# A change to a kernel

A Trainium2 kernel in raw Bass. Each change is traced through the code before it is run; then its result is given, and at the end why.

## The inputs

From the reference program:

~~~python
kernel_name = 'mk_conv_preact_d2_conv_nchw256_f6e5a5'
~~~

The reference program's inputs, by name, type and shape:

~~~text
x: float32 [1, 256, 96, 96]
L0_conv_Wq: float32 [256, 256]
L0_conv_bq: float32 [256]
L0_conv_Wk: float32 [256, 256]
L0_conv_bk: float32 [256]
L0_conv_Wv: float32 [256, 256]
L0_conv_bv: float32 [256]
L1_conv_Wc: float32 [256, 256]
L1_conv_bc: float32 [256]
L1_conv_Woff: float32 [4, 2, 256]
L1_conv_boff: float32 [4, 2]
L1_conv_Wwt: float32 [4, 256]
L1_conv_bwt: float32 [4]
~~~

## The kernel

This version passes the check below. Parts that the changes do not touch are left out, as marked.

~~~python
from contextlib import ExitStack
import numpy as np
import concourse.bass as bass
from concourse import mybir
F32 = mybir.dt.float32
BF16 = mybir.dt.bfloat16
F32R = mybir.dt.float32r
U32 = mybir.dt.uint32
ALU = mybir.AluOpType
ACT = mybir.ActivationFunctionType
AX_X = mybir.AxisListType.X
ds = bass.ds
# ... lines 13 to 51 left out
def shape_constants():
# ... lines 53 to 62 left out
    assert n <= ROWS
# ... lines 64 to 95 left out
def build(nc, x, WqT, bq, WvT, bv, WpT, bp, out):
# ... lines 97 to 101 left out
    with ExitStack() as ctx:
        def sb(name, shape, dt=F32):
            return ctx.enter_context(nc.sbuf_tensor(name, shape, dt))
        def sem(name):
            return ctx.enter_context(nc.semaphore(name))
# ... lines 107 to 115 left out
        def link(eng, ins):
            linked[0] += 1
            ins.then_inc(link_sem, 1)
            eng.wait_ge(link_sem, linked[0])
# ... lines 120 to 132 left out
        with ExitStack() as c0:
# ... lines 134 to 143 left out
            with ExitStack() as c1:
# ... lines 145 to 193 left out
                assert NCH - PRE_CHUNKS == CB * FOURS
                with nc.Block(no_gpsimd_drain=True) as block:
# ... lines 196 to 218 left out
                    def _(dve):
# ... lines 220 to 237 left out
                        link(dve, V.tensor_copy(column("mg"), ps[:, 7, 0:2]))
                        link(dve, V.tensor_tensor(column("d"), mv[:, 0, :], column("mg"), ALU.subtract))
                        link(dve, V.tensor_tensor(column("mean"), column("d"), column("d"), ALU.mult))
# ... lines 241 to 244 left out
                        link(dve, V.reciprocal(column("rstd"), column("std")))
# ... lines 246 to 254 left out
                        for t in range(CB):
# ... lines 256 to 262 left out
                            if t == 0:
                                dve.wait_ge(bq_landed, 16 * 8)
                                link(dve, V.tensor_copy(wq[:, 0, :, :], wq_in))
                                link(dve, V.tensor_tensor(wq[:, 1, :, :], wq_in, wq[:, 0, :, :].bitcast(F32), ALU.subtract))
# ... lines 267 to 269 left out
                            link(dve, V.tensor_reduce(column("mx_")[:, one], mxs[:, t, :], AX_X, ALU.max))
                            link(dve, V.tensor_reduce(column("mn")[:, one], mns[:, t, :], AX_X, ALU.min))
                            link(dve, V.tensor_tensor(column("ptp")[:, one], column("mx_")[:, one], column("mn")[:, one],
                                                      ALU.subtract))
                            link(dve, V.reciprocal(column("rp")[:, one], column("ptp")[:, one]))
                            link(dve, V.tensor_scalar(column("sc")[:, one], column("rp")[:, one],
                                                      LEVELS * (1 + 2.0 ** -22), None, ALU.mult))
                            link(dve, V.tensor_scalar(column("less_mn")[:, one], column("mn")[:, one], -1.0, None, ALU.mult))
                            dve.sem_inc(scale_ready, 1)
                        dve.sem_inc(u_ready, 2)
# ... lines 280 to 298 left out
                    def _(pool):
                        G = nc.gpsimd
                        done = [0]
                        def chain(ins):
                            done[0] += 1
                            ins.then_inc(bias_step, 1)
                            pool.wait_ge(bias_step, done[0])
                        pool.wait_ge(bq_landed, 16 * 8)
                        pool.wait_ge(cst_ready, 4)
                        chain(G.tensor_copy(bqp[0], bq3[:, :]))
                        chain(G.tensor_tensor(bq_rest, bq3[:, :], bqp[0], ALU.subtract))
                        chain(G.tensor_copy(bqp[1], bq_rest))
                        chain(G.tensor_tensor(bq_rest, bq_rest, bqp[1], ALU.subtract))
                        chain(G.tensor_copy(bqp[2], bq_rest))
                        for i in range(3):
                            o = bq_row if i else bq_sum
                            chain(G.tensor_scalar(o, bqp[i], column("eye3")[0:3, i:i + 1], 0.0, ALU.mult, ALU.add))
                            if i:
                                chain(G.tensor_tensor(bq_sum if i == 1 else bqs[0:3, :], bq_sum, bq_row, ALU.add))
                        for t in range(CB):
                            pool.wait_ge(scale_ready, t + 1)
                            with pool.Fori(0, NQ // 2) as j:
                                for u in range(2):
# ... lines 322 to 324 left out
                                    pool.sem_inc(a_seen, 1)
# ... lines 326 to 370 left out
                    def _(pe):
# ... lines 372 to 386 left out
                        pe.sem_inc(v_free, 2)
                        pe.sem_inc(transposed, 2)
                        pe.sem_inc(qt_free, 2)
# ... lines 390 to 438 left out
            with ExitStack() as c2:
# ... lines 440 to 485 left out
                with nc.Block(no_gpsimd_drain=True) as block:
# ... lines 487 to 490 left out
                    def _(dve):
# ... lines 492 to 495 left out
                        link(dve, V.tensor_copy(stack[:, :, :], sums))
# ... lines 497 to 499 left out
                        dve.sem_inc(q_free, 2)
# ... lines 501 to 540 left out
                        for t in range(1, 3):
# ... lines 542 to 545 left out
                            link(dve, V.tensor_tensor(m_f[:, :, 0:cut], so_far[:, :, 0:cut], third[t][:, :, BLOCKS - cut:BLOCKS],
                                                      ALU.max))
                        link(dve, V.tensor_copy(m_p[:, :, 0, :], m_f[:, :, :]))
                        link(dve, V.tensor_tensor(m_r[:, :, :], m_f[:, :, :], m_p[:, :, 0, :], ALU.subtract))
                        link(dve, V.tensor_copy(m_p[:, :, 1, :], m_r[:, :, :]))
                        link(dve, V.tensor_tensor(m_f[:, :, :], m_r[:, :, :], m_p[:, :, 1, :], ALU.subtract))
# ... lines 552 to 555 left out
                    def _(act):
                        S = nc.scalar
                        act.sem_inc(sq_ready, 2)
                        for cb in range(CB):
                            act.sem_inc(low_ready[cb], 2)
                        act.sem_inc(s2_ready, 2)
# ... lines 562 to 586 left out
                    def _(pool):
# ... lines 588 to 592 left out
                        def step(j, u, ahead=True):
                            if ahead:
                                pool.wait_ge(ri_ready, j * 4 + (2 * u + 2))
                                pool.sem_inc(syn_seen, 1)
                                load(j + 1, u)
                            pool.wait_ge(high_ready, j * 4 + (2 * u + 1))
                            pool.sem_inc(high_seen, 1)
# ... lines 600 to 607 left out
                    def _(pe):
# ... lines 609 to 625 left out
                        pe.sem_inc(q_ready, 2)
# ... lines 627 to 667 left out
                                m.then_inc(m_turned, 1)
            with ExitStack() as c3:
                def sb3(name, shape, dt=F32):
                    return c3.enter_context(nc.sbuf_tensor(name, shape, dt))
                SLOTS = 3
                x1_ring = [sb3(f"x1_ring{i}", [P, CB, CHUNK]) for i in range(SLOTS)]
                stage = [[sb3(f"stage{i}{h}", [P, 2, C]) for h in range(2)] for i in range(SLOTS)]
                stats = sb3("stats1", [P, CB, NCH, 6])
                mask_psum = sem("mask_psum")
                y_ready = sem("y_ready")
                y_seen = sem("y_seen")
                x1_ready = sem("x1_ready")
                stats1_done = sem("stats1_done")
                x1_turned = sem("x1_turned")
                x1_kept = sem("x1_kept")
                stage_ready = sem("stage_ready")
                zeros_ready = sem("zeros_ready")
                stored = [sem(f"stored{i}") for i in range(SLOTS)]
                edges_stored = sem("edges_stored")
                X_ROUNDS = NCH // SLOTS
                ROUNDS = NT // SLOTS
                AHEAD = 3
                MOST = (AHEAD - 1) * SLOTS
                QUAD = 4 * C
                FLOWS, LOGITS = slice(C, C + 2 * HEADS), slice(C + 2 * HEADS, NPROJ)
                SKIP = float(2 ** 20)
                ON_DVE = [(k, q) for k in range(HEADS) for q in range(3 if k < 2 else 2)]
                ON_PE = [(k, q) for k in range(HEADS) for q in range(4) if (k, q) not in ON_DVE]
                ND, NP = len(ON_DVE), len(ON_PE)
                weights = sb3("weights", [P, NT, HEADS, 4])
                wsum = sb3("wsum", [P, NT])
                index = sb3("index", [P, NT, HEADS])
                wps = sb3("wps", [P, CB, NPROJ])
                nmr_wide = sb3("nmr_wide", [P, CB, P])
                ones_row = sb3("ones_row", [P, P])
                bias_row = sb3("bias_row", [1, NPROJ])
                bias = sb3("bias", [P, NPROJ])
                grid = sb3("grid", [P, NT, 2 * HEADS])
                x_group = sb3("x_group", [P, CB, SLOTS * P])
                zeros = x_group[0:W, 0, 0:C]
                logit = sb3("logit", [P, MOST, HEADS])
                pos = sb3("pos", [P, MOST, 2 * HEADS])
                low = sb3("low", [P, MOST, 2 * HEADS])
                base = sb3("base", [P, MOST, 2 * HEADS])
                off = sb3("off", [P, MOST, 2 * HEADS])
                far = sb3("far", [P, MOST, 2 * HEADS])
                tent = [sb3(f"tent{i}", [P, MOST, 2 * HEADS]) for i in range(2)]
                row = sb3("row", [P, MOST, HEADS])
                top = sb3("top", [P, MOST])
                expo = sb3("expo", [P, MOST, HEADS])
                total = sb3("total", [P, MOST])
                share = sb3("share", [P, MOST])
                wy = [sb3(f"wy{i}", [P, MOST, HEADS]) for i in range(2)]
                used = [0]
                def from_v(*shape):
                    n = int(np.prod(shape))
                    a = v[:, :, :].rearrange("p c n -> p (c n)")[:, used[0]:used[0] + n]
                    used[0] += n
                    assert used[0] <= CB * HW
                    return a if len(shape) == 1 else a.rearrange("p (a n) -> p a n", n=shape[1])
                quad = [[from_v(QUAD) for _ in range(HEADS)] for _ in range(SLOTS)]
                idx = [sb3(f"idx{i}", [P, HEADS], U32) for i in range(SLOTS)]
                diag = [[from_v(P) for _ in range(NP)] for _ in range(SLOTS)]
                diag_sum = [from_v(P) for _ in range(SLOTS)]
                acc = [from_v(2, C) for _ in range(SLOTS)]
                sample = [from_v(CB, P) for _ in range(SLOTS)]
                ob = [from_v(CB, P) for _ in range(SLOTS)]
                grid_landed = sem("grid_landed")
                quads_clear = sem("quads_clear")
                mean1_in = sem("mean1_in")
                mean1_out = sem("mean1_out")
                var1_in = sem("var1_in")
                var1_out = sem("var1_out")
                std1_in = sem("std1_in")
                std1_out = sem("std1_out")
                wide_ready = sem("wide_ready")
                wps_ready = sem("wps_ready")
                bias_out = sem("bias_out")
                bias_ready = sem("bias_ready1")
                x_ready = sem("x_ready")
# ... lines 748 to 756 stand in the diff
                expo_out = sem("expo_out")
                weights_ready = sem("weights_ready")
                landed = [[sem(f"landed{i}_{k}") for k in range(HEADS)] for i in range(SLOTS)]
                idx_ready = sem("idx_ready")
                idx_seen = sem("idx_seen")
                added = sem("added")
                diag_ready = sem("diag_ready")
                combined = sem("combined")
                sample_ready = sem("sample_ready")
                projected = sem("projected")
                out_ready = sem("out_ready")
                written = [sem(f"written{i}") for i in range(SLOTS)]
                def rounds(eng, step):
                    step(0, True, True)
                    step(1, True, True)
                    with eng.Fori(2, ROUNDS - AHEAD) as j:
                        step(j, True, True)
                    step(ROUNDS - AHEAD, False, True)
                    for j in range(ROUNDS - AHEAD + 1, ROUNDS):
                        step(j, False, False)
                def corners(E, g, chain):
                    r = slice(0, group_tiles(g)[1])
                    chain(E.tensor_scalar(low[:, r, :], pos[:, r, :], -0.5, 0.0, ALU.add, ALU.max))
                    chain(E.tensor_scalar(base[:, r, :], low[:, r, :], W - 2.0, ROUND, ALU.min, ALU.add))
                    chain(E.tensor_scalar(low[:, r, :], base[:, r, :], 1.0, -ROUND, ALU.mult, ALU.add))
                def distances(E, g, chain):
                    r = slice(0, group_tiles(g)[1])
                    chain(E.tensor_tensor(off[:, r, :], low[:, r, :], pos[:, r, :], ALU.subtract))
                def indices(E, g, chain):
                    t0, n = group_tiles(g)
                    r = slice(0, n)
                    def c(x, i):
                        return x[:, r, :].rearrange("p t (k c) -> p (t k) c", c=2)[:, :, i]
                    chain(E.tensor_scalar(base[:, r, :], off[:, r, :], 1.0, 1.0, ALU.mult, ALU.add))
                    chain(E.tensor_tensor(far[:, r, :], off[:, r, :], base[:, r, :], ALU.mult))
                    rows = row[:, r, :].rearrange("p t k -> p (t k)")
                    chain(E.tensor_scalar(rows, c(low, 1), float(W), float(W), ALU.mult, ALU.add))
                    chain(E.tensor_tensor(rows, rows, c(low, 0), ALU.add))
                    chain(E.tensor_scalar(far[:, r, :], far[:, r, :], 2.0, SKIP, ALU.is_gt, ALU.mult))
                    chain(E.tensor_tensor(rows, rows, c(far, 0), ALU.add))
                    chain(E.tensor_tensor(index[:, ds(t0, n), :].rearrange("p t k -> p (t k)"), rows, c(far, 1), ALU.add))
                def flow_bank(g):
                    return (1, 3)[g] if isinstance(g, int) and g < 2 else 7
                def later(t):
                    return not (isinstance(t, int) and t < SLOTS)
                def group_tiles(g):
                    if isinstance(g, int) and g < 2:
                        return ((0, SLOTS), (SLOTS, MOST))[g]
                    return g * SLOTS + SLOTS, SLOTS
                with nc.Block(no_gpsimd_drain=True) as block:
                    @block.sync
                    def _(sp):
                        sp.dma_start(bias_row[:, :], bp.rearrange("(a n) -> a n", a=1)).then_inc(grid_landed, 16)
                        sp.dma_start(grid[:, :, :], k_["grid"]).then_inc(grid_landed, 16)
                        sp.wait_ge(zeros_ready, 1)
                        sp.dma_start(table[0:W, 0:C], zeros).then_inc(edges_stored, 16)
                        sp.dma_start(table[HW:HW + W, C:2 * C], zeros).then_inc(edges_stored, 16)
                        with sp.Fori(0, X_ROUNDS) as j:
                            for u in range(SLOTS):
                                for h in range(2):
                                    sp.wait_ge(stage_ready, j * (2 * SLOTS) + (2 * u + h + 3))
                                    r = j * (SLOTS * CHUNK) + (u * CHUNK + h * 2 * P)
                                    sp.dma_start(table[ds(r + W, 2 * P), 0:C].rearrange("(a p) c -> p a c", p=P),
                                                 stage[u][h][:, :, :]).then_inc(stored[u], 16)
                                    sp.dma_start(table[ds(r, 2 * P), C:2 * C].rearrange("(a p) c -> p a c", p=P),
                                                 stage[u][h][:, :, :]).then_inc(stored[u], 16)
                        with sp.Fori(0, ROUNDS) as j:
                            for u in range(SLOTS):
                                sp.wait_ge(out_ready, j * SLOTS + (u + 1))
                                sp.dma_start(out_c[:, :, ds(j * (SLOTS * P) + u * P, P)], ob[u][:, :, :]).then_inc(written[u], 16)
                        for u in range(SLOTS):
                            sp.wait_ge(written[u], 16 * ROUNDS)
                    @block.gpsimd
                    def _(pool):
                        nc.gpsimd.memset(zeros, 0.0).then_inc(zeros_ready, 1)
                        with pool.Fori(0, X_ROUNDS) as j:
                            for u in range(SLOTS):
                                pool.wait_ge(y_ready, j * SLOTS + (u + 1))
                                pool.sem_inc(y_seen, 1)
                                nc.gpsimd.tensor_tensor(x1_ring[u][:, :, :], xs[:, :, ds(j * (SLOTS * CHUNK) + u * CHUNK, CHUNK)],
                                                        x1_ring[u][:, :, :], ALU.add).then_inc(x1_ready, 1)
                        G = nc.gpsimd
# ... lines 839 to 863 stand in the diff
                                pool.sem_inc(idx_seen, 1)
                            G.tensor_copy(idx[u][:, :], index[:, ds(t, 1), :].rearrange("p a k -> p (a k)")).then_inc(idx_ready, 1)
                            pool.wait_ge(idx_ready, t + 1)
                            pool.sem_inc(idx_seen, 1)
                            for k in range(HEADS):
                                G.indirect_dma_start(quad[u][k][:, :], None, table,
                                                     bass.IndirectOffsetOnAxis(ap=idx[u][:, k:k + 1], axis=0),
# ... lines 871 to 881 stand in the diff
                        pool.wait_ge(quads_clear, SLOTS * HEADS)
                        rounds(pool, step)
                    @block.vector
                    def _(dve):
                        V = nc.vector
                        def stat(i, u):
                            dve.wait_ge(x1_ready, i + 1)
                            for cb in range(CB):
                                V.bn_stats(stats[:, cb, ds(i, 1), :], x1_ring[u][:, cb, :]).then_inc(stats1_done, 1)
                        def product(i, u):
                            dve.wait_ge(mask_psum, i + 1)
                            if not isinstance(i, int):
                                dve.wait_ge(stats1_done, i * 2 + 2 * (1 - SLOTS))
                                dve.wait_ge(x1_turned, i * 2 + 2 * (1 - SLOTS))
                                dve.wait_ge(x1_kept, i + (1 - SLOTS))
                            V.scalar_tensor_tensor(x1_ring[u][:, :, :], ps[:, 2 * u:2 * u + 2, :], 1.0,
                                                   v[:, :, ds(i * CHUNK, CHUNK)], ALU.add, ALU.mult).then_inc(y_ready, 1)
                        for u in range(SLOTS):
                            product(u, u)
                        with dve.Fori(1, X_ROUNDS) as j:
                            for u in range(SLOTS):
                                stat(j * SLOTS + (u - SLOTS), u)
                                product(j * SLOTS + u, u)
                        for u in range(SLOTS):
                            stat(NCH - SLOTS + u, u)
                        dve.wait_ge(stats1_done, 2 * NCH)
                        for t in range(CB):
                            V.bn_aggr(column("mv")[:, 2 * t:2 * t + 2], stats[:, t, :, :].rearrange("p a b -> p (a b)")) \
                                .then_inc(mean1_in, 1)
                        V.memset(ones_row[:, :], 1.0).then_inc(wide_ready, 1)
                        dve.wait_ge(mean1_out, 1)
                        dve.wait_ge(mean1_in, CB)
                        mv = column("mv").rearrange("p (t k) -> p k t", k=2)
                        link(dve, V.tensor_copy(column("mg"), ps[:, 0, 0:2]))
                        link(dve, V.tensor_tensor(column("d"), mv[:, 0, :], column("mg"), ALU.subtract))
                        link(dve, V.tensor_tensor(column("mean"), column("d"), column("d"), ALU.mult))
                        V.tensor_tensor(column("e"), column("mean"), mv[:, 1, :], ALU.add).then_inc(var1_in, 1)
                        dve.wait_ge(var1_out, 1)
                        V.tensor_scalar(column("var1"), ps[:, 0, 2:4], EPS, None, ALU.add).then_inc(std1_in, 1)
                        dve.wait_ge(std1_out, 1)
                        link(dve, V.reciprocal(column("rstd1"), column("mean1")))
                        for t in range(CB):
                            V.tensor_scalar(wps[:, t, FLOWS], wp[:, t, FLOWS], column("rstd1")[:, t:t + 1], W / (W - 1.0),
                                            ALU.mult, ALU.mult).then_inc(wps_ready, 1)
                        for cols in (LOGITS, slice(0, C)):
                            for t in range(CB):
                                V.tensor_scalar(wps[:, t, cols], wp[:, t, cols], column("rstd1")[:, t:t + 1], None,
                                                ALU.mult).then_inc(wps_ready, 1)
                        link(dve, V.scalar_tensor_tensor(column("nmr1"), column("mg"), -1.0, column("rstd1"), ALU.mult, ALU.mult))
                        dve.wait_ge(wide_ready, 1)
                        for t in range(CB):
                            V.tensor_scalar(nmr_wide[:, t, :], ones_row[:, :], column("nmr1")[:, t:t + 1], None,
                                            ALU.mult).then_inc(wide_ready, 1)
                        dve.wait_ge(bias_out, 1)
                        link(dve, V.tensor_copy(bias[:, C:NPROJ], ps[:, 2, C:NPROJ]))
                        dve.wait_ge(grid_landed, 32)
                        link(dve, V.scalar_tensor_tensor(grid[:, :, :], bias[:, None, FLOWS].broadcast_to([P, NT, 2 * HEADS]),
                                                         W / (W - 1.0), grid[:, :, :], ALU.mult, ALU.add))
                        STEPS = 14
                        def chain(g, i, ins):
                            ins.then_inc(flow_step, 1)
                            dve.wait_ge(flow_step, g * STEPS + (i + 1))
                        def begin_group(g):
                            t0, n = group_tiles(g)
                            r = slice(0, n)
                            dve.wait_ge(flow_psum, g + 1)
                            both = ps[:, flow_bank(g), 0:n * NFLOW].rearrange("p (t f) -> p t f", f=NFLOW)
                            chain(g, 0, V.tensor_tensor(pos[:, r, :], both[:, :, 0:2 * HEADS], grid[:, ds(t0, n), :], ALU.add))
                            chain(g, 1, V.tensor_tensor(logit[:, r, :], both[:, :, 2 * HEADS:NFLOW],
                                                        bias[:, None, LOGITS].broadcast_to([P, n, HEADS]), ALU.add))
                            dve.sem_inc(flow_ready, 1)
                            chain(g, 2, V.tensor_reduce(top[:, r], logit[:, r, :], AX_X, ALU.max))
                            chain(g, 3, V.tensor_tensor(expo[:, r, :], logit[:, r, :], top[:, r, None].broadcast_to([P, n, HEADS]),
                                                        ALU.subtract))
                            dve.sem_inc(expo_in, 1)
                        def finish_group(g):
                            t0, n = group_tiles(g)
                            r = slice(0, n)
                            dve.wait_ge(expo_out, g + 1)
                            chain(g, 4, V.tensor_reduce(total[:, r], expo[:, r, :], AX_X, ALU.add))
                            chain(g, 5, V.reciprocal(share[:, r], total[:, r]))
                            chain(g, 6, V.tensor_tensor(expo[:, r, :], expo[:, r, :], share[:, r, None].broadcast_to([P, n, HEADS]),
                                                        ALU.mult))
                            dve.wait_ge(tent_ready, g * 2 + 2)
                            side = [tent[i][:, r, :].rearrange("p t (k c) -> p (t k) c", c=2) for i in range(2)]
                            for i in range(2):
                                chain(g, 7 + i, V.tensor_tensor(wy[i][:, r, :].rearrange("p t k -> p (t k)"), side[i][:, :, 1],
                                                                expo[:, r, :].rearrange("p t k -> p (t k)"), ALU.mult))
                            here = weights[:, ds(t0, n), :, :]
                            w4 = here.rearrange("p t k q -> p (t k) q")
                            for i in range(2):
                                for k in range(2):
                                    chain(g, 9 + 2 * i + k, V.tensor_tensor(w4[:, :, 2 * i + k], side[i][:, :, 0],
                                                                            wy[k][:, r, :].rearrange("p t k -> p (t k)"), ALU.mult))
                            chain(g, 13, V.tensor_reduce(wsum[:, ds(t0, n)], here.rearrange("p t k q -> p t (k q)"), AX_X, ALU.add))
                            dve.sem_inc(weights_ready, 1)
                        def add(j, u):
                            t = j * SLOTS + u
                            sums = [ps[:, 6, i * C:(i + 1) * C] for i in range(2)]
                            for n, (k, q) in enumerate(ON_DVE):
                                if n == 0 or ON_DVE[n - 1][0] != k:
                                    dve.wait_ge(landed[u][k], j * 16 + 16)
                                src = quad[u][k][:, q * C:(q + 1) * C]
                                w = weights[:, ds(t, 1), k, q]
                                s = sums[n % 2]
                                o = acc[u][:, n % 2, :] if n >= ND - 2 else s
                                if not (isinstance(t, int) and t == 0 and n < 2):
                                    dve.wait_ge(added, t * ND + (n - 1))
                                if n == ND - 2 and later(t):
                                    dve.wait_ge(combined, t + (1 - SLOTS))
                                if n < 2:
                                    V.tensor_scalar(o, src, w, None, ALU.mult).then_inc(added, 1)
                                else:
                                    V.scalar_tensor_tensor(o, src, w, s, ALU.mult, ALU.add).then_inc(added, 1)
                        def step(j, begin, finish):
                            for u in range(SLOTS):
                                add(j, u)
                            if finish:
# ... lines 1000 to 1015 stand in the diff
                        S = nc.scalar
                        def leave(j, u):
                            i = j * SLOTS + u
                            act.wait_ge(x1_ready, i + 1)
                            S.copy(xs[:, :, ds(i * CHUNK, CHUNK)], x1_ring[u][:, :, :]).then_inc(x1_kept, 1)
                            if isinstance(i, int) and i == NCH - 1:
                                act.wait_ge(std1_in, 1)
                                S.activation(column("mean1"), column("var1"), ACT.Sqrt).then_inc(std1_out, 1)
                            for h in range(2):
                                act.wait_ge(x1_turned, i * 2 + (h + 1))
                                if h == 0 and not (isinstance(j, int) and j == 0):
                                    act.wait_ge(stored[u], j * 64)
                                S.copy(stage[u][h][:, :, :].rearrange("p a c -> p (a c)"), ps[:, 6 + h, :]) \
                                    .then_inc(stage_ready, 1)
                        for u in range(SLOTS):
                            leave(0, u)
                        with act.Fori(1, X_ROUNDS - 1) as j:
                            for u in range(SLOTS):
                                leave(j, u)
                        for u in range(SLOTS):
                            leave(X_ROUNDS - 1, u)
                        def tents(g):
                            _, n = group_tiles(g)
                            r = slice(0, n)
                            act.wait_ge(off_ready, g + 1)
                            if not (isinstance(g, int) and g == 0):
                                act.wait_ge(weights_ready, g)
                            S.activation(tent[0][:, r, :], off[:, r, :], ACT.Abs).then_inc(dist_ready, 1)
                            S.activation(tent[1][:, r, :], off[:, r, :], ACT.Abs, bias=column("one")).then_inc(dist_ready, 1)
                            act.wait_ge(dist_ready, g * 2 + 2)
                            for i in range(2):
                                S.activation(tent[i][:, r, :], tent[i][:, r, :], ACT.Relu, scale=-1.0, bias=column("one")) \
                                    .then_inc(tent_ready, 1)
                            act.wait_ge(expo_in, g + 1)
                            S.activation(expo[:, r, :], expo[:, r, :], ACT.Exp).then_inc(expo_out, 1)
                        def copy_group(g):
                            t0, n = group_tiles(g)
                            act.wait_ge(flow_psum, g)
                            S.copy(x_group[:, :, :], xs[:, :, ds(t0 * P, n * P)]).then_inc(x_ready, 1)
                        def diags(t, u):
                            if later(t):
                                act.wait_ge(combined, t + (1 - SLOTS))
                            for n, (k, q) in enumerate(ON_PE):
                                S.activation(diag[u][n][:, :], ident[:, :], ACT.Copy, scale=weights[:, ds(t, 1), k, q]) \
                                    .then_inc(diag_ready, 1)
                            if later(t):
                                act.wait_ge(projected, t + (1 - SLOTS))
                            S.activation(diag_sum[u][:, :], ident[:, :], ACT.Copy, scale=wsum[:, ds(t, 1)]).then_inc(diag_ready, 1)
                        def keep(t, u):
                            act.wait_ge(combined, t + 1)
                            S.copy(sample[u][:, :, :], ps[:, 2 * u:2 * u + 2, 0:P]).then_inc(sample_ready, 1)
                        def result(j, t, u):
                            act.wait_ge(projected, t + 1)
                            if later(t):
                                act.wait_ge(written[u], j * 16)
                            S.copy(ob[u][:, :, :], ps[:, 2 * u:2 * u + 2, P:2 * P]).then_inc(out_ready, 1)
                        def step(j, begin, finish):
                            for u in range(SLOTS):
                                t = j * SLOTS + u
                                if isinstance(t, int) and t == SLOTS - 1:
                                    act.wait_ge(weights_ready, 2)
                                if isinstance(t, int) and t == (ROUNDS - 1) * SLOTS - 1:
                                    act.wait_ge(weights_ready, ROUNDS - AHEAD + 2)
                                if not (isinstance(t, int) and t == NT - 1):
                                    diags(t + 1, (u + 1) % SLOTS)
                                keep(t, u)
                                if not (isinstance(t, int) and t == 0):
                                    result(j + (-1 if u == 0 else 0), t + -1, (u - 1) % SLOTS)
                                if u == 0 and begin:
                                    copy_group(j + 2)
                                if u == 1 and finish:
                                    tents(j + 1)
                        tents(0)
                        act.wait_ge(weights_ready, 1)
                        diags(0, 0)
                        rounds(act, step)
                        result(ROUNDS - 1, NT - 1, SLOTS - 1)
                    @block.tensor
                    def _(pe):
                        T = nc.tensor
# ... lines 1096 to 1110 left out
                        pe.sem_inc(stage_ready, 2)
# ... lines 1112 to 1188 left out
                        def step(j, begin, finish):
                            for u in range(SLOTS):
                                t = j * SLOTS + u
                                combine(j, u)
                                if not (isinstance(t, int) and t == 0):
                                    project(t + -1, (u - 1) % SLOTS)
                                if u == 1 and begin:
                                    pe.wait_ge(x_ready, j + 1)
                                    pe.wait_ge(flow_ready, j + 2)
# ... lines 1198 to 1223 left out
~~~

## The check

Each version is built for the chip and then run in the instruction-level simulator with its race detector on. The run must end, and the outputs must be finite and agree with the reference within bounds. A version can fail by a data race, a semaphore race, a deadlock, NaN or inf, wrong values, a read of memory that it has not written, or a refusal by the build. The simulator fills memory that was never written with NaN and refuses most reads of bytes that still belong to an earlier tile. The race detector takes semaphore waits and drains, with what follows from them, as order. Queue order serves between TensorE's matmuls and transposes, except in the row-tile case below; on another engine it does not order a compute instruction's write after an earlier compute instruction's read, whatever the distance. It also counts as data races, when nothing orders them, two engines on one PSUM bank and 32-partition quadrant, reads included; two matmuls from different row tiles of one tiling mode into one bank and quadrant; and two Pool instructions in which different Q7 cores both read or both write the same 16 partitions, the cores being counted from each operand's start partition. A wait on an engine's compute instruction covers its earlier compute instructions. Most reads of SBUF or PSUM bytes last written under another tensor's name are refused, padding included.

## Change 1, to the kernel above

~~~diff
--- before.py
+++ after.py
@@ -748,9 +748,9 @@
                 flow_psum = sem("flow_psum")
                 flow_ready = sem("flow_ready")
                 flow_step = sem("flow_step")
-                pool_step = sem("pool_step")
+                find_step = sem("find_step")
                 off_ready = sem("off_ready")
-                first_found = sem("first_found")
+                found = sem("found")
                 dist_ready = sem("dist_ready")
                 tent_ready = sem("tent_ready")
                 expo_in = sem("expo_in")
@@ -839,25 +839,6 @@
                         for u in range(SLOTS):
                             for k in range(HEADS):
                                 G.memset(quad[u][k], 0.0).then_inc(quads_clear, 1)
-                        STEPS = 11
-                        def find_group(g):
-                            done = [0]
-                            def settle():
-                                pool.sem_inc(idx_seen, 1)
-                            def chain(ins):
-                                done[0] += 1
-                                ins.then_inc(pool_step, 1)
-                                pool.wait_ge(pool_step, g * STEPS + (done[0] - STEPS))
-                                settle()
-                            pool.wait_ge(flow_ready, g + 1)
-                            settle()
-                            corners(G, g, chain)
-                            pool.wait_ge(dist_ready, g * 2)
-                            settle()
-                            distances(G, g, chain)
-                            pool.sem_inc(off_ready, 1)
-                            indices(G, g, chain)
-                            assert done[0] == STEPS
                         def gather(t, u):
                             if later(t):
                                 pool.wait_ge(combined, t + (1 - SLOTS))
@@ -871,11 +852,11 @@
                                                      bounds_check=HW + W - 1, oob_is_err=False) \
                                     .then_inc(landed[u][k], 16)
                         def step(j, begin, finish):
+                            pool.wait_ge(found, j + 1)
+                            pool.sem_inc(idx_seen, 1)
                             for u in range(SLOTS):
                                 gather(j * SLOTS + u, u)
-                            if finish:
-                                find_group(j + 1)
-                        pool.wait_ge(first_found, 1)
+                        pool.wait_ge(found, 1)
                         for u in range(len(stored)):
                             pool.wait_ge(stored[u], 64 * (NCH // len(stored)))
                         pool.wait_ge(edges_stored, 32)
@@ -1000,16 +981,29 @@
                                 finish_group(j + 1)
                             if begin:
                                 begin_group(j + 2)
+                                find_group(j + 2)
+                        FIND_STEPS = 11
+                        def find_group(g):
+                            done = [0]
+                            def settle(ins):
+                                done[0] += 1
+                                ins.then_inc(find_step, 1)
+                                dve.wait_ge(find_step, g * FIND_STEPS + done[0])
+                            corners(V, g, settle)
+                            if not (isinstance(g, int) and g == 0):
+                                dve.wait_ge(dist_ready, g * 2)
+                            distances(V, g, settle)
+                            dve.sem_inc(off_ready, 1)
+                            indices(V, g, settle)
+                            assert done[0] == FIND_STEPS
+                            dve.sem_inc(found, 1)
                         begin_group(0)
-                        corners(V, 0, lambda ins: link(dve, ins))
-                        distances(V, 0, lambda ins: link(dve, ins))
-                        dve.sem_inc(off_ready, 1)
-                        indices(V, 0, lambda ins: link(dve, ins))
-                        dve.sem_inc(first_found, 1)
+                        find_group(0)
                         dve.wait_ge(bias_out, 2)
                         V.tensor_copy(bias[:, 0:C], ps[:, 4, 0:C]).then_inc(bias_ready, 1)
                         finish_group(0)
                         begin_group(1)
+                        find_group(1)
                         rounds(dve, step)
                     @block.scalar
                     def _(act):
~~~

### Trace

1. Hunks.
- Hunk 1: `pool_step` becomes `find_step`, `first_found` becomes `found`; the semaphore count is unchanged.
- Hunk 2: Pool's `find_group` goes, with its waits on `flow_ready` (g+1), `dist_ready` (2g), `pool_step`, and its `off_ready` increment.
- Hunk 3: Pool's `step` now waits `found >= j + 1` before gathering and no longer calls `find_group`; the prologue waits `found >= 1`.
- Hunk 4: DVE gains `find_group(g)` (`corners`, `distances`, `indices` on `V`, touching `pos`, `low`, `base`, `off`, `far`, `row`, `index`). It is called for 0 and 1 in the prologue and for j+2 after `begin_group(j + 2)`.

2. Groups. SLOTS=3, AHEAD=3, MOST=6. Group 0 is tiles 0-2, group 1 is tiles 3-8, group g>=2 is tiles 3g+3..3g+5. With R=ROUNDS, `begin` holds for j=0..R-4 and `finish` for j=0..R-3. Groups begun: 0, 1, 2..R-2. Old code found 0 on DVE and 1..R-2 on Pool. New code finds 0, 1 and j+2 = 2..R-2, the same set. The last group covers tiles 3R-3..3R-1 = NT-1. `found` ends at R-1.

3. `find_step` counts. `corners` 3, `distances` 1, `indices` 7: 11, equal to `FIND_STEPS`. Group 0 waits 1..11, group 1 waits 12..22, group g waits 11g+1..11g+11. Groups run in ascending order on DVE alone, so every wait is met by the instruction just issued. `find_group` is defined after `step` but before `rounds(dve, step)` calls it, so the name resolves.

4. `dist_ready >= 2g` on DVE. `tents(g-1)` brings it to 2g with its two Abs reads of `off`.
- find(1), prologue: needs tents(0), which needs `off_ready >= 1` from find(0). `finish_group(0)` has already consumed tents(0).
- Round 0: finish(1) needs `expo_out >= 2` and `tent_ready >= 4` from tents(1), in ACT's round 0 at u=1. That needs `off_ready >= 2`, given by find(1) in the prologue, and `weights_ready >= 1`. find(2) then needs `dist_ready >= 4`, already reached.
- Round j: finish(j+1) precedes find(j+2), so tents(j+1) is complete and 2(j+2) is reached.
The overwrite of `off` is therefore ordered behind ACT's reads by this wait.

5. Shared scratch on DVE. Does `begin_group(g+1)` overwrite `pos` while find(g) reads it? Each find instruction is followed by `dve.wait_ge(find_step, ...)`, so the last `pos` read (`distances`) is complete before anything later issues. `pos` is written by `chain(g, 0, ...)`, which waits on `flow_step`, before `corners` reads it; this replaces the lost `flow_ready` wait. `low`, `base`, `far`, `row` are now touched only by DVE under `settle`. `off_ready` is raised by `sem_inc` after the settle wait of `distances`, so ACT reads finished data. `found` is raised after the settle of the `index` write.

6. ACT's write of `tent` and `expo`. tents(g) waits `weights_ready >= g`, raised at the end of finish(g-1), which covers DVE's reads of `tent`. `expo` stays behind `expo_in >= g + 1`.

7. Who writes the `index` rows that Pool reads? Pool round j copies `index[:, ds(t, 1), :]` for t=3j..3j+2.
- j=0: tiles 0-2, group 0, needs found>=1; waits 1.
- j=1: tiles 3-5, group 1, needs 2; waits 2.
- j=2: tiles 6-8, group 1, needs 2; waits 3.
- j>=3: group j-1, needs j; waits j+1.
The wait is sufficient on every trip and one stronger than needed from j=2. Groups write disjoint `index` rows, so no later write lands on a row being read.

8. Can the stronger wait be met in the middle trips? Pool round j needs find(j), done in DVE round j-2 after `add(j-2, ·)`. Those adds need the gathers of round j-2 only. For example Pool j=4 needs found>=5, raised by find(4) in DVE round 2. No cycle arises here.

9. Last trips. `rounds` runs `step(R-3, False, True)`, then `step(R-2, False, False)` and `step(R-1, False, False)`. The new wait in Pool's `step` sits outside any `if`, so it runs on all of them.
- j=R-3: waits R-2; met by find(R-3).
- j=R-2: waits R-1; met by find(R-2) in DVE round R-4.
- j=R-1: waits `found >= R`.
Increments of `found`: find(0), find(1), and one per round with `begin`, j=0..R-4, which is R-3. The total is 2+(R-3) = R-1, agreeing with step 2. `found` is created in this block and `dve.sem_inc(found, 1)` is its only printed increment. The count agrees with the passing code's own constant: ACT's last wait is `weights_ready >= ROUNDS - AHEAD + 2` = R-1, the number of groups. The value R is never reached.

10. Following it. Pool stops at the head of round R-1 and issues no gather for tiles NT-3..NT-1. DVE's `add(R-1, 0)` waits `landed[0][k] >= (R-1)*16 + 16`, which stays at 16(R-1). ACT's `keep` waits on `combined`, whose increments are in left-out PE lines. Regardless of those lines, Pool and DVE never end. The shortfall does not depend on the value of R, which is itself left out.

11. Operand legality on DVE, since a build refusal would come first. All operands are fp32 SBUF tiles starting at partition 0, so two-input instructions share a quadrant. The same `corners`, `distances` and `indices` were built on `V` for g=0; the new element is g as a loop register in `with eng.Fori(2, ROUNDS - AHEAD)`. There `r` is the static `slice(0, 3)`, and the one dynamic operand is `index[:, ds(t0, n), :]`. It has the same form as the DVE output `wsum[:, ds(t0, n)]` and `weights[:, ds(t0, n), :, :]`, with an element-aligned offset inside NT. The waits `g * FIND_STEPS + done[0]` are expressions of the same kind as `g * STEPS + (i + 1)`. The Trainium skill does not say how many sequencer registers such expressions may take, so a refusal there is not shown. No new buffer is allocated.

12. Semaphore races before the stall. `found`, `find_step` and `off_ready` each have one incrementing engine, and `off_ready` now has DVE alone. Pool's new wait is followed by `pool.sem_inc(idx_seen, 1)`, and no printed line waits on `idx_seen`, so the changed number of its increments alters no threshold. `dist_ready` waits are at even values that complete both Abs instructions of a group.

13. Weighing. Steps 3 to 8 and 12 close every data and semaphore hazard of the move, and step 11 shows no refusal. Step 9 gives a fault that is certain on every schedule: the last round waits for `found >= ROUNDS` while only ROUNDS-1 increments exist. The forecast is that the kernel builds, runs cleanly through round R-2 and then hangs with Pool on `found` and DVE on `landed`.

Verdict before the run: it deadlocks (chance of passing: 2 in 100).

### Result

The version deadlocked.

~~~text
DeadlockException: Deadlock detected!
simulate(): machine quiescent with 6 timeline(s) still parked — deadlock:
  The program has branches, so an instruction said to be still to come may never run.
  Core 0: PL is stuck at I-2400 (EventSemaphore, just before kernel.py:846): found (Sem193) is 23 and must be >= 24. Everything found on this core that adds to it has run; DVE I-3482 (EventSemaphore, just after kernel.py:797) is the last in program order.
  Core 0: PE is stuck at I-5316 (EventSemaphore, just before kernel.py:1162): landed0_0 (Sem199) is 368 and must be >= 384. PL I-2408 (DMACopy, kernel.py:850) would add 16, but comes 5 instructions after I-2400, where PL is stuck.
  Core 0: DVE is stuck at I-3659 (EventSemaphore, just before kernel.py:974): landed0_0 (Sem199) is 368 and must be >= 384. PL I-2408 (DMACopy, kernel.py:850) would add 16, but comes 5 instructions after I-2400, where PL is stuck.
  Core 0: SP is stuck at I-5571 (FusedRegOps, just before kernel.py:826): out_ready (Sem218) is 68 and must be >= 69. ACT I-4290 (TensorCopy, kernel.py:1065) would add 1, but comes 2 instructions after I-4287, where ACT is stuck; 3 more instructions would add to it.
  Core 0: ACT is stuck at I-4287 (TensorCopy, kernel.py:1060): combined (Sem215) is 69 and must be >= 70. PE I-5342 (Matmult, kernel.py:1167) would add 1, but comes 19 instructions after I-5316, where PE is stuck; 2 more instructions would add to it.
~~~

## Trying a fix

Step 9 found this fault: Pool's last round, j = 23 with ROUNDS = 24, waits found >= 24, while DVE raises found to 23. Its tiles lie in group 22, which 23 covers, so the repair caps the wait at ROUNDS - 1.

~~~diff
--- before.py
+++ after.py
@@ -853,5 +853,5 @@
                                     .then_inc(landed[u][k], 16)
                         def step(j, begin, finish):
-                            pool.wait_ge(found, j + 1)
+                            pool.wait_ge(found, min(j + 1, ROUNDS - 1) if isinstance(j, int) else j + 1)
                             pool.sem_inc(idx_seen, 1)
                             for u in range(SLOTS):
~~~

Only the unrolled last trip changes its threshold; the Fori trips keep j + 1, at most 21. The count 23 still follows the settled write of the last index rows, and no later increment of found exists. Pool can then issue the last three tiles' gathers, which release landed and the stages behind it. The run already got through round 22, so the remaining risk is a fault visible only in the last round or in the final comparison. Chance of passing: 93 in 100.

The patched version passed the check.

The run confirms that `found` at 23 suffices for the last round and that no further fault shows; the patched version was not run on a chip. It cures the fault and keeps the whole move to DVE. Rounds 2 to 22 still wait for one group more than they read; a threshold of `j` there would do. "The run already got through round 22" is inexact: `out_ready` at 68 leaves tile 68's output unwritten, and SP is still parked on it. Step 13's "runs cleanly through round R-2" is inexact in the same way.

## Why change 1 failed

The deciding rule comes from the code: a wait threshold may not exceed the increments issued. In the passing kernel Pool waited only once on `first_found`, and it found the later groups itself under `pool_step` waits, calling `find_group` only in rounds with `finish`.

A chip would hang too (not run): the Trainium skill, "Debugging Trainium Hangs", lists unsatisfiable semaphore waits as a cause of hangs.

The trace in hindsight. Step 9 decided it, and its count holds. Step 10's stall of Pool and DVE is borne out. It left PE's waits open because those lines are left out; the message shows PE parked on `landed0_0` as well. Step 11's doubt about sequencer registers is settled: the kernel built. The patched version keeps the DVE `find_group`, so the hazards closed in steps 3 to 6 and 12 raised nothing in the simulator. Step 7 had already listed what each round needs.

To carry over. When a per-round wait is added, count the producer's increments and compare them with the threshold of every round, the last one included. Unless other waits already order the round's reads, the threshold must cover the group that the round reads, and in every case the producer must be able to reach it without work that comes after the wait.
